# A change to a kernel

A Trainium2 kernel in raw Bass for eight cores. Each change is traced through the code before it is run; then its result is given, and at the end why.

## The inputs

The reference program's inputs, by name, type and shape, before any split over the cores:

~~~text
dense_ctx: float32 [1024, 16]
ids: int32 [1024, 39]
tbl_0: float32 [12500, 16]
tbl_1: float32 [1000, 16]
tbl_2: float32 [1250, 16]
tbl_3: float32 [12500, 16]
tbl_4: float32 [125000, 16]
tbl_5: float32 [1000, 16]
tbl_6: float32 [1000, 16]
tbl_7: float32 [12500, 16]
tbl_8: float32 [1250, 16]
tbl_9: float32 [12500, 16]
tbl_10: float32 [1000, 16]
tbl_11: float32 [12500, 16]
tbl_12: float32 [1250, 16]
tbl_13: float32 [1250, 16]
tbl_14: float32 [1000, 16]
tbl_15: float32 [1000, 16]
tbl_16: float32 [1000, 16]
tbl_17: float32 [1000, 16]
tbl_18: float32 [125000, 16]
tbl_19: float32 [12500, 16]
tbl_20: float32 [125000, 16]
tbl_21: float32 [1000, 16]
tbl_22: float32 [12500, 16]
tbl_23: float32 [12500, 16]
tbl_24: float32 [1250, 16]
tbl_25: float32 [125000, 16]
tbl_26: float32 [12500, 16]
tbl_27: float32 [125000, 16]
tbl_28: float32 [125000, 16]
tbl_29: float32 [12500, 16]
tbl_30: float32 [1250, 16]
tbl_31: float32 [125000, 16]
tbl_32: float32 [1250, 16]
tbl_33: float32 [1250, 16]
tbl_34: float32 [1000, 16]
tbl_35: float32 [1000, 16]
tbl_36: float32 [12500, 16]
tbl_37: float32 [1250, 16]
tbl_38: float32 [1000, 16]
W_top1: float32 [272, 512]
b_top1: float32 [512]
W_top2: float32 [512, 256]
b_top2: float32 [256]
W_top3: float32 [256, 1]
L0_rec_w0: float32 [1521, 128]
L0_rec_b0: float32 [128]
L0_rec_w1: float32 [4992, 128]
L0_rec_b1: float32 [128]
L0_rec_w2: float32 [4992, 128]
L0_rec_b2: float32 [128]
~~~

## The kernel

This version passes the check below.

~~~python
from contextlib import ExitStack
import concourse.bass as bass
from concourse import mybir
FIELDS, DIM, BATCH, MAPS = 39, 16, 1024, 128
CORES = 8
PART = 128
BATCH_C = BATCH // CORES
BATCH_T = PART // DIM
TILES = BATCH_C // BATCH_T
GROUP_TILES = (1, 1, 2, 3, 3, 3, 3)
GROUPS = len(GROUP_TILES)
FIRST = tuple(sum(GROUP_TILES[:g]) for g in range(GROUPS + 1))
GROUP_OF = tuple(g for g in range(GROUPS) for _ in range(GROUP_TILES[g]))
T_MAX = max(GROUP_TILES)
N_MAX = T_MAX * PART
DELTAS = FIELDS // 2 + 1
SHIFTS = 3
ROWS = SHIFTS * FIELDS
PAIR_K = -(-DELTAS // SHIFTS)
BLOCK_EXAMPLES = {1: (3, 3, 2), 2: (6, 6, 4), 3: (8, 8, 8)}
GATHER_B = tuple(BLOCK_EXAMPLES[t] for t in GROUP_TILES)
GATHER_C = tuple(max(b) for b in GATHER_B)
GATHER_0 = tuple(sum(GATHER_C[:g]) for g in range(GROUPS + 1))
GATHERS = GATHER_0[-1]
STORED = tuple(SHIFTS * c * DIM for c in GATHER_C)
GATHER_EARLY = GATHER_0[4] + 2
GATHER_TILE = (3, 3, 3, 3, 2, 3, 3, 2)
POOL_FOLDS = range(8, 13)
PAIR_FOLDS = 8
MOVED = 2
LAST = TILES - 1
WARM, WARM_PAIRS, WARM_END = 30, (1, 1, 0, 0), (1, 1)
LAST_SUMS = 6
SECOND_AT = PAIR_K * (SHIFTS - 1)
FIRST_AT = tuple(PAIR_K * r for r in range(SHIFTS))
SHIFT_COLS = SHIFTS * (FIELDS + SECOND_AT + PAIR_K - 1)
SEL_COLS = SHIFT_COLS + ROWS
STEPS_OF = {1: ((0, 2), (2, 4), (4, 7)), 2: ((0, 2), (2, 4), (4, 6), (6, 7)), 3: tuple((k, k + 1) for k in range(PAIR_K))}
STEPS = tuple(STEPS_OF[t] if g else STEPS_OF[2] for g, t in enumerate(GROUP_TILES))
STEP_0 = tuple(sum(len(s) for s in STEPS[:g]) for g in range(GROUPS + 1))
PAIR_BUFS = 4
PER = 4
CHUNKS = -(-FIELDS // PER)
BANKS = 4
ACT_CHUNKS = (0, 2, 4, 6, 8)
ACT_C = len(ACT_CHUNKS)
SUMS = 5
ACT_FIELDS = sum(min(PER, FIELDS - PER * c) for c in ACT_CHUNKS)
DVE_FIELDS = FIELDS - ACT_FIELDS
COLS = FIELDS + 1
HALF = COLS // 2
LAG = 2
HIDDEN1, HIDDEN2 = 512, 256
FOLD_C = 9
FIRST_LAYER_SLOTS = (None, None, (-2, 2, 3), (0, 2, 5), (4, 3, 5), (0, 3, 6), (0, 3, 6))
def width(c):
    return min(PER, FIELDS - PER * c)
def dve_steps(c):
    return sum(width(k) for k in range(c + 1) if k not in ACT_CHUNKS)
def sums(tile):
    return SUMS * tile - min(tile, PAIR_FOLDS)
def act_steps(c):
    return sum(1 for k in range(c + 1) if k in ACT_CHUNKS)
class Slots:
    def __init__(self, g):
        host = CHUNKS * FIRST[g - 1]
        last = CHUNKS * FIRST[g] - 1
        if g == 1:
            self.pair, self.mm = [-1, -1, 0], [2, 4, 5]
        else:
            start, step, to_mm = FIRST_LAYER_SLOTS[g]
            self.pair = [host + start + step * q for q in range(len(STEPS[g]))]
            self.mm = [at + to_mm for at in self.pair]
        self.turn = max(self.pair[-1] + 4, 4) if g == 1 else max(host + 2, self.pair[0] + 3)
        self.turned = self.turn + 1
        self.x1_high, self.x1_low = min(self.mm[-1] + 1, last), min(self.mm[-1] + 2, last)
        assert host <= self.turned and self.mm[-1] <= last and host <= self.x1_high
SLOTS = [(g, Slots(g)) for g in range(1, GROUPS)]
def wait(engine, sem, value):
    if value > 0:
        engine.wait_ge(sem, value)
def cin_kernel(nc, ids_f, table, select, dense_t, mask, fields, w0ab, b0, w1, b1, w2, b2,
               wt1, wtc, bt1, wt2, bt2, wt3, out):
    fp32, f32r, i32 = mybir.dt.float32, mybir.dt.float32r, mybir.dt.int32
    ALU, ACT = mybir.AluOpType, mybir.ActivationFunctionType
    ctx = ExitStack()
    with ctx:
        def sb(name, shape, dt=fp32):
            return ctx.enter_context(nc.sbuf_tensor(name, shape, dt))
        def pb(name, shape, dt=fp32):
            return ctx.enter_context(nc.psum_tensor(name, shape, dt))
        def sem(name):
            return ctx.enter_context(nc.semaphore(name))
        mask_sb = sb("mask_sb", [PART, BATCH_T])
        field_sel = sb("field_sel", [ROWS, FIELDS])
        w0_raw = sb("w0_raw", [ROWS, 2, PAIR_K * MAPS])
        w0_sum = sb("w0_sum", [ROWS, PAIR_K * MAPS])
        w1_hi = sb("w1_hi", [PART, FIELDS * MAPS], f32r)
        w1_lo = sb("w1_lo", [PART, FIELDS * MAPS], f32r)
        w2_sb = sb("w2_sb", [PART, FIELDS, MAPS])
        b0_col = sb("b0_col", [PART, 1])
        b1_row = sb("b1_row", [PART, MAPS])
        b2_col = sb("b2_col", [PART, 1])
        b2_16 = sb("b2_16", [PART, 1])
        wt1_sb = sb("wt1_sb", [PART, 2, HIDDEN1])
        wt1_ctx = sb("wt1_ctx", [DIM, HIDDEN1])
        wt2_sb = sb("wt2_sb", [PART, HIDDEN1 // PART, HIDDEN2])
        wt3_sb = sb("wt3_sb", [PART, HIDDEN2 // PART])
        bt1_col = sb("bt1_col", [PART, HIDDEN1 // PART])
        bt2_col = sb("bt2_col", [PART, HIDDEN2 // PART])
        dense_sb = sb("dense_sb", [DIM, BATCH_C])
        ids_sb = sb("ids_sb", [ROWS, 2, GATHERS], i32)
        idx = sb("idx", [ROWS, GATHERS], i32)
        emb = sb("emb", [ROWS, GATHERS * DIM])
        sel = sb("sel", [ROWS, SEL_COLS + SHIFTS])
        emb_first = sb("emb_first", [ROWS, MOVED, PART])
        warm = sb("warm", [PART, 512], mybir.dt.bfloat16)
        x0_dram = {g: nc.dram_tensor(f"x0_dram{g}", (2 * ROWS, STORED[g] // SHIFTS), fp32, kind="Internal").ap()
                   for g in range(MOVED, GROUPS)}
        x0_rep = [sb(f"x0_rep{h}", [ROWS, N_MAX]) for h in range(2)]
        x0_shift = [sb(f"x0_shift{h}", [ROWS, PAIR_K * max(STORED)]) for h in range(2)]
        x0_t = sb("x0_t", [PART, 2, T_MAX, COLS])
        pair = sb("pair", [ROWS, PAIR_BUFS, 512])
        x1_hi = [sb(f"x1_hi{h}", [PART, N_MAX], f32r) for h in range(2)]
        x1_lo = [sb(f"x1_lo{h}", [PART, N_MAX], f32r) for h in range(2)]
        act_part = sb("act_part", [PART, 2, ACT_FIELDS, MAPS])
        dve_part = sb("dve_part", [PART, 2, 2, MAPS])
        x2_t = sb("x2_t", [PART, 4, MAPS])
        x0_diag = sb("x0_diag", [PART, 2, T_MAX, COLS, BATCH_T])
        p_sb = sb("p_sb", [PART, COLS, BATCH_C])
        z = sb("z", [PART, BATCH_C])
        y_sb = sb("y_sb", [1, BATCH_C])
        hid1 = sb("hid1", [PART, HIDDEN1 // PART, BATCH_C])
        hid2 = sb("hid2", [PART, HIDDEN2 // PART, BATCH_C])
        w1_raw = p_sb[:, :, :].rearrange("p a b -> p (a b)")
        t_ps = pb("t_ps", [PART, BANKS, 512])
        top_ps = pb("top_ps", [PART, 512])
        x1_ps = pb("x1_ps", [PART, 512])
        p_ps = pb("p_ps", [PART, 512])
        sh_ps = pb("sh_ps", [PART, 512])
        s_ids = sem("s_ids")
        s_idx = sem("s_idx")
        s_emb = [sem(f"s_emb{g}") for g in range(GROUPS)]
        s_store = {g: sem(f"s_store{g}") for g in range(MOVED, GROUPS)}
        s_load = {g: sem(f"s_load{g}") for g in range(MOVED, GROUPS)}
        s_shift = {g: [sem(f"s_shift{g}_{h}") for h in range(2)] for g in range(MOVED, GROUPS)}
        s_sel = sem("s_sel")
        s_warm = sem("s_warm")
        s_first = [sem(f"s_first{g}") for g in range(MOVED)]
        s_moved = sem("s_moved")
        s_rep = sem("s_rep")
        s_w0 = sem("s_w0")
        s_const = sem("s_const")
        s_w1 = [sem(f"s_w1_{c}") for c in range(CHUNKS // 2)]
        s_late = sem("s_late")
        s_set = sem("s_set")
        s_w0sum = sem("s_w0sum")
        s_whi = sem("s_whi")
        s_wlo = sem("s_wlo")
        s_b2 = sem("s_b2")
        s_pair = sem("s_pair")
        s_mm0 = sem("s_mm0")
        s_xhi = sem("s_xhi")
        s_xlo = sem("s_xlo")
        s_turn = sem("s_turn")
        s_x0t = sem("s_x0t")
        s_t = sem("s_t")
        s_acc = sem("s_acc")
        s_fold = sem("s_fold")
        s_fold_pool = sem("s_fold_pool")
        s_fold_pair = sem("s_fold_pair")
        s_join = sem("s_join")
        s_act = sem("s_act")
        s_sum = sem("s_sum")
        s_x2 = sem("s_x2")
        s_diag = sem("s_diag")
        s_p = sem("s_p")
        s_pe = sem("s_pe")
        s_z2 = sem("s_z2")
        s_z = sem("s_z")
        s_last = sem("s_last")
        s_top = sem("s_top")
        s_hid_act = sem("s_hid_act")
        s_hid_dve = sem("s_hid_dve")
        s_y = sem("s_y")
        s_out = sem("s_out")
        block = ctx.enter_context(nc.Block())
        def pair_part(x, g, q):
            a, e = STEPS[g][q]
            return x[:, (STEP_0[g] + q) % PAIR_BUFS, 0:(e - a) * PART * GROUP_TILES[g]]
        def last_bank(half):
            return (p_ps[:, 0:HALF * BATCH_T], t_ps[:, BANKS - 1, 0:HALF * BATCH_T])[half]
        def moved_bank(g, q):
            if q is None:
                return top_ps[0:ROWS, 0:PART]
            a, e = STEPS[g][q]
            bank, at = ((t_ps[0:ROWS, q, :], 0) if g == 0 else (p_ps[0:ROWS, :], a) if e <= PER else
                        (sh_ps[0:ROWS, :], 0))
            return bank[:, at * PART:(at + e - a) * PART]
        def moved_count(g, q):
            before = sum(len(STEPS[h]) + 1 for h in range(g))
            return before + 2 + (q if g == 0 else max(q, 1))
        def first_columns(r):
            start = sum(GATHER_B[0][:r]) * DIM
            return slice(start, start + GATHER_B[0][r] * DIM)
        def gathered(g, r):
            return emb[:, GATHER_0[g] * DIM:GATHER_0[g] * DIM + GATHER_B[g][r] * DIM]
        def top_bank(m):
            return (top_ps[:, 0:BATCH_C], x1_ps[:, 0:BATCH_C], t_ps[:, 0, 0:BATCH_C], t_ps[:, 1, 0:BATCH_C],
                    t_ps[:, 2, 0:BATCH_C], t_ps[:, 3, 0:BATCH_C], p_ps[0:1, 0:BATCH_C])[m]
        def w1_piece(c):
            return 2 * c * PER, min(2 * (c + 1) * PER, FIELDS)
        def load_w1(engine, c):
            a, e = w1_piece(c)
            engine.dma_start(w1_raw[:, a * MAPS:e * MAPS].rearrange("p (i s) -> p i s", s=MAPS),
                             w1[:, a * MAPS:e * MAPS].rearrange("p (i s) -> p i s", s=MAPS)).then_inc(s_w1[c], 16)
        def w1_cols(c):
            return slice(c * PER * MAPS, min((c + 1) * PER, FIELDS) * MAPS)
        @block.sync
        def _(sp):
            sp.dma_start(ids_sb[:, :, :], ids_f).then_inc(s_ids, 16)
            sp.dma_start(w0_raw[:, :, :], w0ab).then_inc(s_w0, 16)
            consts = [(mask_sb[:, :], mask), (field_sel[:, :], fields),
                      (b0_col[:, :], b0.rearrange("(p a) -> p a", a=1)),
                      (b2_col[:, :], b2.rearrange("(p a) -> p a", a=1)),
                      (b1_row[:, :], b1.rearrange("(a s) -> a s", a=1).broadcast_to([PART, MAPS]))]
            for dst, src in consts:
                sp.dma_start(dst, src).then_inc(s_const, 16)
            def store(g):
                sp.wait_ge(s_emb[g], 16 * GATHER_C[g])
                n = GATHER_C[g] * DIM
                src = emb[:, GATHER_0[g] * DIM:GATHER_0[g] * DIM + n]
                for row in (0, ROWS):
                    sp.dma_start(x0_dram[g][row:row + ROWS, :], src).then_inc(s_store[g], 16)
            def load(g):
                sp.wait_ge(s_store[g], 16 * 2)
                sp.wait_ge(s_pair, STEP_0[g - 1])
                sp.wait_ge(s_turn, g - 1)
                n, row = GROUP_TILES[g] * PART, STORED[g]
                src = bass.AP(x0_dram[g].tensor, FIRST_AT[0] * row, [[row, FIELDS], [PAIR_K * row, SHIFTS], [1, n]])
                sp.dma_start(x0_rep[g % 2][:, 0:n], src).then_inc(s_load[g], 16)
                for a, e in ((0, 2), (2, PAIR_K)):
                    src = bass.AP(x0_dram[g].tensor, (SECOND_AT + a) * row,
                                  [[row, FIELDS], [0, SHIFTS], [1, (e - a) * row]])
                    sp.dma_start(x0_shift[g % 2][:, a * row:e * row], src).then_inc(s_shift[g][a > 0], 16)
            sp.wait_ge(s_w0sum, 1)
            load_w1(sp, 1)
            sp.wait_ge(s_emb[0], 16 * GATHER_C[0])
            load_w1(sp, 2)
            sp.wait_ge(s_emb[1], 16 * GATHER_C[1])
            for c in range(3, CHUNKS // 2):
                load_w1(sp, c)
            for g in range(MOVED, 5):
                store(g)
                load(g)
            late = [(w2_sb[:, :, :], w2.rearrange("p (i s) -> p i s", s=MAPS)),
                    (wt1_sb[:, :, :], wt1.rearrange("p (k m) -> p k m", m=HIDDEN1)),
                    (wt1_ctx[:, :], wtc),
                    (wt2_sb[:, :, :], wt2.rearrange("p (k m) -> p k m", m=HIDDEN2)),
                    (wt3_sb[:, :], wt3),
                    (bt1_col[:, :], bt1),
                    (bt2_col[:, :], bt2),
                    (dense_sb[:, :], dense_t)]
            for dst, src in late:
                sp.dma_start(dst, src).then_inc(s_late, 16)
            for g in range(5, GROUPS):
                store(g)
                load(g)
            sp.wait_ge(s_y, 1)
            sp.dma_start(out.rearrange("n a -> a n"), y_sb[:, :]).then_inc(s_out, 16)
            sp.wait_ge(s_out, 16)
        @block.gpsimd
        def _(pool):
            def gather(q):
                g = next(g for g in range(GROUPS) if q < GATHER_0[g + 1])
                rows = len(GATHER_B[g]) * FIELDS
                pool.indirect_dma_start(emb[0:rows, q * DIM:(q + 1) * DIM], None, table,
                                        bass.IndirectOffsetOnAxis(ap=idx[0:rows, q:q + 1], axis=0)).then_inc(s_emb[g], 16)
            def sum_parts(tile):
                u = act_part[:, tile % 2, :, :]
                def add(step, to, of, count):
                    if step:
                        pool.wait_ge(s_sum, sums(tile) + step)
                    pool.tensor_tensor(u[:, to:to + count, :], u[:, to:to + count, :], u[:, of:of + count, :],
                                       ALU.add).then_inc(s_sum, 1)
                if tile in POOL_FOLDS:
                    pool.wait_ge(s_act, ACT_C * tile + 3)
                    pool.tensor_tensor(u[:, 4:8, :], u[:, 4:8, :], u[:, 8:12, :], ALU.add).then_inc(s_fold_pool, 1)
                    pool.wait_ge(s_fold_pool, tile - POOL_FOLDS.start + 1)
                else:
                    pool.wait_ge(s_fold, tile + 1 - len([t for t in POOL_FOLDS if t < tile]))
                if tile < PAIR_FOLDS:
                    pool.wait_ge(s_fold_pair, tile + 1)
                    add(0, 4, 12, 4)
                    at = 1
                else:
                    pool.wait_ge(s_act, ACT_C * tile + 4)
                    add(0, 4, 12, 4)
                    pool.wait_ge(s_act, ACT_C * tile + 5)
                    add(1, 4, 16, 4)
                    at = 2
                add(at, 4, 6, 2)
                add(at + 1, 2, 4, 2)
                pool.wait_ge(s_join, tile + 1)
                add(at + 2, 0, 2, 2)
                pool.wait_ge(s_sum, sums(tile + 1))
                wait(pool, s_p, tile - 3)
                pool.tensor_tensor(x2_t[:, tile % 4, :], u[:, 0, :], u[:, 1, :], ALU.add).then_inc(s_x2, 1)
            pool.wait_ge(s_idx, 1)
            for q in range(GATHER_EARLY):
                gather(q)
            for tile in range(LAST):
                sum_parts(tile)
                at = GATHER_EARLY + sum(GATHER_TILE[:tile])
                for q in range(at, GATHER_EARLY + sum(GATHER_TILE[:tile + 1])):
                    gather(q)
        @block.scalar
        def _(act):
            def w1_high(c):
                act.wait_ge(s_w1[c // 2], 16)
                act.activation(w1_hi[:, w1_cols(c)], w1_raw[:, w1_cols(c)], ACT.Copy).then_inc(s_whi, 1)
            def block_out(g):
                r = SHIFTS - 1
                act.wait_ge(s_emb[g], 16 * GATHER_C[g])
                if g == 0:
                    act.wait_ge(s_sel, 16)
                act.activation(emb_first[:, g, first_columns(r)], gathered(g, r), ACT.Copy,
                               scale=sel[:, SEL_COLS + r:SEL_COLS + r + 1]).then_inc(s_first[g], 1)
            def rep_out(g):
                act.wait_ge(s_moved, moved_count(g, 0) - (1 if g == 0 else 2))
                act.activation(x0_rep[g][:, 0:PART], moved_bank(g, None), ACT.Copy).then_inc(s_rep, 1)
            def x0t_out(g):
                act.wait_ge(s_turn, g + 1)
                if g == 0:
                    act.wait_ge(s_set, 1)
                else:
                    wait(act, s_acc, DVE_FIELDS * FIRST[g - 1])
                    wait(act, s_act, ACT_C * FIRST[g - 1])
                    wait(act, s_diag, BATCH_T * (g - 1))
                t = GROUP_TILES[g]
                src = sh_ps[:, 0:t * FIELDS].rearrange("p (t r) -> p t r", t=t)
                act.activation(x0_t[:, g % 2, 0:t, 0:FIELDS], src, ACT.Copy).then_inc(s_x0t, 1)
            def diagonal(g, batch):
                if batch == 0:
                    act.wait_ge(s_x0t, g + 1)
                    if g >= 2:
                        act.wait_ge(s_p, FIRST[g - 1])
                t = GROUP_TILES[g]
                act.activation(x0_diag[:, g % 2, 0:t, :, batch], x0_t[:, g % 2, 0:t, :], ACT.Copy,
                               scale=mask_sb[:, batch:batch + 1]).then_inc(s_diag, 1)
            def x1_high(g):
                act.wait_ge(s_mm0, STEP_0[g + 1])
                if g >= 2:
                    act.wait_ge(s_t, CHUNKS * FIRST[g - 1])
                n = PART * GROUP_TILES[g]
                act.activation(x1_hi[g % 2][:, 0:n], x1_ps[:, 0:n], ACT.Identity, bias=b0_col[:, :]).then_inc(s_xhi, 1)
            def scale_chunk(tile, c):
                g = GROUP_OF[tile]
                t = tile - FIRST[g]
                act.wait_ge(s_t, CHUNKS * tile + c + 1)
                if c == ACT_CHUNKS[0]:
                    act.wait_ge(s_x0t, g + 1)
                    wait(act, s_x2, tile - 1)
                for w in range(width(c)):
                    i = PER * c + w
                    ins = act.activation(act_part[:, tile % 2, PER * ACT_CHUNKS.index(c) + w, :],
                                         t_ps[:, (CHUNKS * tile + c) % BANKS, w * MAPS:(w + 1) * MAPS],
                                         ACT.Copy, scale=x0_t[:, g % 2, t, i:i + 1])
                ins.then_inc(s_act, 1)
            def p_out(tile):
                act.wait_ge(s_p, tile + 1)
                if tile == 0:
                    act.wait_ge(s_wlo, CHUNKS)
                b = BATCH_T * tile
                act.activation(p_sb[:, :, b:b + BATCH_T],
                               p_ps[:, 0:COLS * BATCH_T].rearrange("p (i b) -> p i b", b=BATCH_T),
                               ACT.Copy).then_inc(s_pe, 1)
            def p_out_last(half):
                act.wait_ge(s_p, TILES + half)
                act.activation(p_sb[:, half * HALF:(half + 1) * HALF, BATCH_T * LAST:BATCH_C],
                               last_bank(half).rearrange("p (i b) -> p i b", b=BATCH_T), ACT.Copy).then_inc(s_pe, 1)
            def top_out(m):
                act.wait_ge(s_top, m + 1)
                if m < 4:
                    act.activation(hid1[:, m, :], top_bank(m), ACT.Relu, bias=bt1_col[:, m:m + 1]).then_inc(s_hid_act, 1)
                elif m < 6:
                    act.activation(hid2[:, m - 4, :], top_bank(m), ACT.Relu,
                                   bias=bt2_col[:, m - 4:m - 3]).then_inc(s_hid_act, 1)
                else:
                    act.activation(y_sb[:, :], top_bank(m), ACT.Copy).then_inc(s_y, 1)
            act.dma_start(sel[:, :], select).then_inc(s_sel, 16)
            load_w1(act, 0)
            block_out(0)
            w1_high(0)
            rep_out(0)
            block_out(1)
            for c in range(1, 3):
                w1_high(c)
            act.wait_ge(s_const, 16 * 5)
            x1_high(0)
            x0t_out(0)
            w1_high(3)
            rep_out(1)
            for c in range(4, 6):
                w1_high(c)
            act.activation(b2_16[:, :], b2_col[:, :], ACT.Copy, scale=float(DIM)).then_inc(s_b2, 1)
            for tile in range(TILES):
                g = GROUP_OF[tile]
                for c in range(CHUNKS):
                    at, sg = CHUNKS * tile + c, (tile - FIRST[g]) * CHUNKS + c
                    for h, slots in SLOTS:
                        if at == slots.x1_high:
                            x1_high(h)
                    if c in ACT_CHUNKS:
                        scale_chunk(tile, c)
                    if tile == 0 and 6 + 2 * c < CHUNKS:
                        w1_high(6 + 2 * c)
                        w1_high(7 + 2 * c)
                    for h, slots in SLOTS:
                        if at == slots.turned:
                            x0t_out(h)
                    if GROUP_TILES[g] == 1:
                        if sg < BATCH_T:
                            diagonal(g, sg)
                    elif sg % 2 == 1 and sg // 2 < BATCH_T:
                        diagonal(g, sg // 2)
                    if c == 4 and tile >= LAG:
                        p_out(tile - LAG)
            p_out(LAST - 1)
            act.wait_ge(s_late, 16 * 8)
            for half in range(2):
                p_out_last(half)
            act.wait_ge(s_z2, 1)
            act.wait_ge(s_b2, 1)
            act.activation(z[:, :], sh_ps[:, 0:BATCH_C], ACT.Identity, bias=b2_16[:, :]).then_inc(s_z, 1)
            for m in (0, 2, 4, 6):
                top_out(m)
        @block.tensor
        def _(pe):
            def chunk(tile, c):
                g = GROUP_OF[tile]
                t = tile - FIRST[g]
                seq = CHUNKS * tile + c
                if tile == 0:
                    pe.wait_ge(s_wlo, c + 1)
                if c == 0 and t == 0:
                    pe.wait_ge(s_xlo, g + 1)
                if seq >= BANKS:
                    back_tile, back_c = divmod(seq - BANKS, CHUNKS)
                    if back_c in ACT_CHUNKS:
                        pe.wait_ge(s_act, ACT_C * back_tile + act_steps(back_c))
                    else:
                        pe.wait_ge(s_acc, DVE_FIELDS * back_tile + dve_steps(back_c))
                cols = slice(c * PER * MAPS, (c * PER + width(c)) * MAPS)
                dst = t_ps[:, seq % BANKS, 0:width(c) * MAPS]
                hi, lo = (x[g % 2][:, t * PART:(t + 1) * PART] for x in (x1_hi, x1_lo))
                pe.matmul(dst, hi, w1_hi[:, cols], start=True, stop=False)
                pe.matmul(dst, hi, w1_lo[:, cols], start=False, stop=False)
                pe.matmul(dst, lo, w1_hi[:, cols], start=False, stop=True).then_inc(s_t, 1)
            def layer0(g, q):
                n = PART * GROUP_TILES[g]
                pe.wait_ge(s_pair, STEP_0[g] + q + 1)
                if q == 0:
                    wait(pe, s_xlo, g)
                dst = x1_ps[:, 0:n]
                a, e = STEPS[g][q]
                for k in range(a, e):
                    ins = pe.matmul(dst, w0_sum[:, k * MAPS:(k + 1) * MAPS],
                                    pair_part(pair, g, q)[:, (k - a) * n:(k - a + 1) * n],
                                    start=(k == 0), stop=(k == PAIR_K - 1))
                ins.then_inc(s_mm0, 1)
            def turn_x0(g):
                if g < MOVED:
                    pe.wait_ge(s_rep, g + 1)
                    wait(pe, s_pair, STEP_0[g + 1] if g else 0)
                else:
                    pe.wait_ge(s_load[g], 16)
                wait(pe, s_x0t, g)
                for t in range(GROUP_TILES[g]):
                    ins = pe.matmul(sh_ps[:, t * FIELDS:(t + 1) * FIELDS],
                                    x0_rep[g % 2][:, t * PART:(t + 1) * PART], field_sel[:, :],
                                    start=True, stop=True)
                ins.then_inc(s_turn, 1)
            def products(tile):
                g = GROUP_OF[tile]
                t = tile - FIRST[g]
                pe.wait_ge(s_x2, tile + 1)
                pe.wait_ge(s_diag, BATCH_T * (g + 1))
                wait(pe, s_pe, tile)
                pe.matmul(p_ps[:, 0:COLS * BATCH_T], x2_t[:, tile % 4, :],
                          x0_diag[:, g % 2, t, :, :].rearrange("p i b -> p (i b)"), start=True, stop=True).then_inc(s_p, 1)
            def products_last():
                g = GROUP_OF[LAST]
                t = LAST - FIRST[g]
                pe.wait_ge(s_diag, BATCH_T * (g + 1))
                pe.wait_ge(s_pe, LAST)
                own = (dve_part[:, LAST % 2, 0, :], dve_part[:, LAST % 2, 1, :])
                pe.wait_ge(s_acc, DVE_FIELDS * TILES)
                for half in range(2):
                    fields = x0_diag[:, g % 2, t, half * HALF:(half + 1) * HALF, :].rearrange("p i b -> p (i b)")
                    for n, part in enumerate(own):
                        pe.matmul(last_bank(half), part, fields, start=(n == 0), stop=False)
                pe.wait_ge(s_last, LAST_SUMS)
                for half in range(2):
                    fields = x0_diag[:, g % 2, t, half * HALF:(half + 1) * HALF, :].rearrange("p i b -> p (i b)")
                    pe.matmul(last_bank(half), act_part[:, LAST % 2, 4, :], fields, start=False,
                              stop=True).then_inc(s_p, 1)
            def move(g):
                if g == 0:
                    pe.wait_ge(s_sel, 16)
                pe.wait_ge(s_first[g], SHIFTS)
                wait(pe, s_x0t, g)
                for q in (None,) + tuple(range(len(STEPS[g]))):
                    dst = moved_bank(g, q)
                    starts = (SHIFT_COLS,) if q is None else tuple(SHIFTS * (SECOND_AT + k) for k in range(*STEPS[g][q]))
                    for n, at in enumerate(starts):
                        ins = pe.matmul(dst[:, n * PART:(n + 1) * PART], sel[:, at:at + ROWS], emb_first[:, g, :],
                                        start=True, stop=True)
                    ins.then_inc(s_moved, 1)
            def keep_warm(count, bank):
                for _ in range(count):
                    pe.matmul(bank, warm[:, 0:PART], warm[:, :], start=True, stop=True)
            def layer2():
                pe.wait_ge(s_pe, TILES)
                for i in range(FIELDS):
                    if i == HALF:
                        pe.wait_ge(s_pe, TILES + 1)
                    ins = pe.matmul(sh_ps[:, 0:BATCH_C], w2_sb[:, i, :], p_sb[:, i, :], start=(i == 0),
                                    stop=(i == FIELDS - 1))
                ins.then_inc(s_z2, 1)
            def top1_context(m):
                pe.matmul(top_bank(m), wt1_ctx[:, m * PART:(m + 1) * PART], dense_sb[:, :], start=True, stop=False)
            def top1_linear(m):
                pe.matmul(top_bank(m), wt1_sb[:, 0, m * PART:(m + 1) * PART], p_sb[:, FIELDS, :], start=False, stop=False)
            def top1_cross(m):
                pe.matmul(top_bank(m), wt1_sb[:, 1, m * PART:(m + 1) * PART], z[:, :], start=False,
                          stop=True).then_inc(s_top, 1)
            def hidden_done(m):
                pe.wait_ge(s_hid_act if m % 2 == 0 else s_hid_dve, m // 2 + 1)
            def top2(m):
                for k in range(4):
                    if m == 4:
                        hidden_done(k)
                    ins = pe.matmul(top_bank(m), wt2_sb[:, k, (m - 4) * PART:(m - 3) * PART], hid1[:, k, :],
                                    start=(k == 0), stop=(k == 3))
                ins.then_inc(s_top, 1)
            def top3():
                for k in range(2):
                    hidden_done(4 + k)
                    ins = pe.matmul(top_bank(6), wt3_sb[:, k:k + 1], hid2[:, k, :], start=(k == 0), stop=(k == 1))
                ins.then_inc(s_top, 1)
            pe.wait_ge(s_warm, 1)
            keep_warm(WARM, p_ps[:, :])
            move(0)
            for q in range(len(STEPS[0])):
                pe.wait_ge(s_w0sum, 1)
                keep_warm(WARM_PAIRS[q], p_ps[:, :])
                layer0(0, q)
            pe.wait_ge(s_const, 16 * 5)
            turn_x0(0)
            for tile in range(TILES):
                for c in range(CHUNKS):
                    at = CHUNKS * tile + c
                    chunk(tile, c)
                    if at == 0:
                        move(1)
                    for h, slots in SLOTS:
                        if at == slots.turn:
                            turn_x0(h)
                        for q in range(len(STEPS[h])):
                            if at == slots.mm[q]:
                                layer0(h, q)
                    if c == 2 and tile >= LAG:
                        products(tile - LAG)
            products(LAST - 1)
            pe.wait_ge(s_late, 16 * 8)
            pe.wait_ge(s_act, ACT_C * LAST + act_steps(6))
            pe.wait_ge(s_acc, DVE_FIELDS * LAST + dve_steps(7))
            for m in range(4):
                top1_context(m)
            pe.wait_ge(s_act, ACT_C * TILES)
            keep_warm(WARM_END[0], t_ps[:, 2, :])
            products_last()
            keep_warm(WARM_END[1], t_ps[:, 2, :])
            layer2()
            for m in range(4):
                top1_linear(m)
            pe.wait_ge(s_z, 1)
            for m in range(4):
                top1_cross(m)
            for m in (4, 5):
                top2(m)
            top3()
        @block.vector
        def _(dve):
            def blocks_out(g):
                dve.wait_ge(s_emb[g], 16 * GATHER_C[g])
                if g == 0:
                    dve.wait_ge(s_sel, 16)
                for r in range(SHIFTS - 1):
                    dve.tensor_scalar(emb_first[:, g, first_columns(r)], gathered(g, r),
                                      sel[:, SEL_COLS + r:SEL_COLS + r + 1], None, op0=ALU.mult).then_inc(s_first[g], 1)
            def pair_product(g, q):
                a, e = STEPS[g][q]
                n = PART * GROUP_TILES[g]
                wait(dve, s_mm0, STEP_0[g] + q + 1 - PAIR_BUFS)
                if g < MOVED:
                    dve.wait_ge(s_moved, moved_count(g, q))
                    if q == 0:
                        dve.wait_ge(s_rep, g + 1)
                    second = moved_bank(g, q).rearrange("p (k n) -> p k n", n=n)
                else:
                    if q == 0:
                        dve.wait_ge(s_load[g], 16)
                    dve.wait_ge(s_shift[g][e > 2], 16)
                    second = x0_shift[g % 2][:, a * STORED[g]:e * STORED[g]].rearrange("p (k n) -> p k n", k=e - a)[:, :, 0:n]
                first = x0_rep[g % 2][:, 0:n].rearrange("p (k n) -> p k n", k=1).broadcast_to([ROWS, e - a, n])
                dve.tensor_tensor(pair_part(pair, g, q).rearrange("p (k n) -> p k n", n=n), first, second,
                                  ALU.mult).then_inc(s_pair, 1)
            def x1_low(g):
                n = PART * GROUP_TILES[g]
                dve.wait_ge(s_xhi, g + 1)
                dve.scalar_tensor_tensor(out=x1_lo[g % 2][:, 0:n], in0=x1_ps[:, 0:n], scalar=b0_col[:, :],
                                         in1=x1_hi[g % 2][:, 0:n].bitcast(fp32), op0=ALU.add,
                                         op1=ALU.subtract).then_inc(s_xlo, 1)
            def w1_low(c):
                dve.wait_ge(s_whi, c + 1)
                cols = w1_cols(c)
                dve.tensor_tensor(w1_lo[:, cols], w1_raw[:, cols], w1_hi[:, cols].bitcast(fp32),
                                  ALU.subtract).then_inc(s_wlo, 1)
            def sum_last(step):
                u = act_part[:, LAST % 2, :, :]
                out, other, chunks = ((u[:, 5:8, :], u[:, 1:4, :], 2), (u[:, 4:8, :], u[:, 8:12, :], 3),
                                      (u[:, 4:8, :], u[:, 12:16, :], 4), (u[:, 4:8, :], u[:, 16:20, :], 5),
                                      (u[:, 4:6, :], u[:, 6:8, :], 5), (u[:, 4, :], u[:, 5, :], 5))[step]
                dve.wait_ge(s_act, ACT_C * LAST + chunks)
                wait(dve, s_last, step)
                dve.tensor_tensor(out, out, other, ALU.add).then_inc(s_last, 1)
            def top_out(m):
                dve.wait_ge(s_top, m + 1)
                out, bias = (hid1[:, m, :], bt1_col[:, m:m + 1]) if m < 4 else (hid2[:, m - 4, :], bt2_col[:, m - 4:m - 3])
                dve.tensor_scalar(out, top_bank(m), bias, 0.0, op0=ALU.add, op1=ALU.max).then_inc(s_hid_dve, 1)
            def add_chunk(tile, c):
                g = GROUP_OF[tile]
                t = tile - FIRST[g]
                dve.wait_ge(s_t, CHUNKS * tile + c + 1)
                if dve_steps(c) == width(c):
                    dve.wait_ge(s_x0t, g + 1)
                    dve.wait_ge(s_act, ACT_C * tile + 1)
                for w in range(width(c)):
                    step = dve_steps(c) - width(c) + w
                    acc = dve_part[:, tile % 2, step % 2, :]
                    src = t_ps[:, (CHUNKS * tile + c) % BANKS, w * MAPS:(w + 1) * MAPS]
                    x0 = x0_t[:, g % 2, t, PER * c + w:PER * c + w + 1]
                    if step == 0:
                        other = b1_row[:, :]
                    elif step == 1:
                        other = act_part[:, tile % 2, 0, :]
                    else:
                        other = acc
                        dve.wait_ge(s_acc, DVE_FIELDS * tile + step - 1)
                    dve.scalar_tensor_tensor(out=acc, in0=src, scalar=x0, in1=other,
                                             op0=ALU.mult, op1=ALU.add).then_inc(s_acc, 1)
            def fold(tile):
                dve.wait_ge(s_act, ACT_C * tile + 3)
                u = act_part[:, tile % 2, :, :]
                dve.tensor_tensor(u[:, 4:8, :], u[:, 4:8, :], u[:, 8:12, :], ALU.add).then_inc(s_fold, 1)
            def fold_pair(tile):
                dve.wait_ge(s_act, ACT_C * (tile + 1))
                u = act_part[:, tile % 2, :, :]
                dve.tensor_tensor(u[:, 12:16, :], u[:, 12:16, :], u[:, 16:20, :], ALU.add).then_inc(s_fold_pair, 1)
            def join(tile):
                dve.wait_ge(s_acc, DVE_FIELDS * (tile + 1))
                dve.tensor_tensor(act_part[:, tile % 2, 0, :], dve_part[:, tile % 2, 0, :],
                                  dve_part[:, tile % 2, 1, :], ALU.add).then_inc(s_join, 1)
            dve.memset(warm[:, :], 1.0).then_inc(s_warm, 1)
            dve.wait_ge(s_ids, 16)
            dve.tensor_tensor(idx[:, :], ids_sb[:, 0, :], ids_sb[:, 1, :], ALU.add).then_inc(s_idx, 1)
            dve.memset(x0_t[:, :, :, FIELDS:COLS], 1.0).then_inc(s_set, 1)
            dve.wait_ge(s_w0, 16)
            dve.tensor_tensor(w0_sum[:, :], w0_raw[:, 0, :], w0_raw[:, 1, :], ALU.add).then_inc(s_w0sum, 1)
            blocks_out(0)
            for q in range(len(STEPS[0])):
                pair_product(0, q)
            blocks_out(1)
            for c in range(2):
                w1_low(c)
            dve.wait_ge(s_const, 16 * 5)
            x1_low(0)
            w1_low(2)
            for q in range(2):
                pair_product(1, q)
            w1_low(3)
            w1_low(4)
            for tile in range(TILES):
                for c in range(CHUNKS):
                    at = CHUNKS * tile + c
                    if tile == 0 and c % 2 == 0 and 5 + c // 2 < CHUNKS:
                        w1_low(5 + c // 2)
                    for h, slots in SLOTS:
                        if at == slots.x1_low:
                            x1_low(h)
                    if c not in ACT_CHUNKS:
                        add_chunk(tile, c)
                    if tile == LAST:
                        for step in range(LAST_SUMS):
                            if c == (3, 5, 7, 9, 9, 9)[step]:
                                sum_last(step)
                    elif c == FOLD_C and tile not in POOL_FOLDS:
                        fold(tile)
                    if c == 0 and tile:
                        if tile <= PAIR_FOLDS:
                            fold_pair(tile - 1)
                        join(tile - 1)
                    for h, slots in SLOTS:
                        for q in range(len(STEPS[h])):
                            if at == slots.pair[q]:
                                pair_product(h, q)
            dve.wait_ge(s_late, 16 * 8)
            for m in (1, 3, 5):
                top_out(m)
def kernel(**inputs):
    import numpy as np
    import concourse.bacc as bacc
    from concourse.bass_utils import run_bass_kernel_spmd
    nc = bacc.Bacc("TRN2", target_bir_lowering=False, num_devices=CORES)
    shared = {}
    def dram(name, a):
        a = np.ascontiguousarray(a)
        shared[name] = a
        return nc.dram_tensor(name, a.shape, mybir.dt.from_np(a.dtype), kind="ExternalInput").ap()
    examples = np.zeros((SHIFTS, GATHERS), np.int64)
    for g in range(GROUPS):
        for c in range(GATHER_C[g]):
            start = FIRST[g] * BATCH_T
            for r, n in enumerate(GATHER_B[g]):
                examples[r, GATHER_0[g] + c] = start + min(c, n - 1)
                start += n
    examples = np.tile(examples, (FIELDS, 1))
    field_of = np.repeat(np.arange(FIELDS), SHIFTS)[:, None]
    tables = [np.asarray(inputs[f"tbl_{f}"]) for f in range(FIELDS)]
    first_row = np.cumsum([0] + [t.shape[0] for t in tables[:-1]]).astype(np.int32)
    base = np.repeat(first_row[field_of], GATHERS, axis=1)
    mask = np.repeat(np.eye(BATCH_T, dtype=np.float32), DIM, axis=0)
    w0 = np.asarray(inputs["L0_rec_w0"]).reshape(FIELDS, FIELDS, MAPS)
    w0ab = np.zeros((FIELDS, SHIFTS, 2, PAIR_K, MAPS), np.float32)
    field = np.arange(FIELDS)
    for r in range(SHIFTS):
        for k in range(PAIR_K):
            i, j, delta = (field + FIRST_AT[r]) % FIELDS, (field + SECOND_AT + k) % FIELDS, SECOND_AT + k - FIRST_AT[r]
            if delta < DELTAS:
                w0ab[:, r, 0, k] = w0[i, j]
                if delta:
                    w0ab[:, r, 1, k] = w0[j, i]
    w0ab = w0ab.reshape(ROWS, 2, PAIR_K * MAPS)
    select = np.zeros((FIELDS, SHIFTS, SEL_COLS + SHIFTS), np.float32)
    for m in range(SHIFT_COLS):
        select[m // SHIFTS % FIELDS, :, m] = 1
    for r in range(SHIFTS):
        for f in range(FIELDS):
            select[(f + FIRST_AT[r]) % FIELDS, :, SHIFT_COLS + f * SHIFTS + r] = 1
        select[:, r, SEL_COLS + r] = 1
    select = select.reshape(ROWS, SEL_COLS + SHIFTS)
    fields = np.zeros((ROWS, FIELDS), np.float32)
    fields[np.arange(FIELDS) * SHIFTS, np.arange(FIELDS)] = 1
    ids = np.asarray(inputs["ids"]).reshape(CORES, BATCH_C, FIELDS)
    dense = np.asarray(inputs["dense_ctx"]).reshape(CORES, BATCH_C, DIM)
    per_core = [{"ids_f": np.stack([ids[c][examples, field_of], base], axis=1),
                 "dense_t": np.ascontiguousarray(dense[c].T)} for c in range(CORES)]
    args = [nc.dram_tensor("ids_f", (ROWS, 2, GATHERS), mybir.dt.int32, kind="ExternalInput").ap(),
            dram("table", np.concatenate(tables, axis=0)),
            dram("select", select),
            nc.dram_tensor("dense_t", (DIM, BATCH_C), mybir.dt.float32, kind="ExternalInput").ap(),
            dram("mask", mask), dram("fields", fields), dram("w0ab", w0ab)]
    def by_row(a, of):
        return a.reshape(-1, of, a.shape[-1]).transpose(1, 0, 2).reshape(of, -1)
    for name in ("L0_rec_b0", "L0_rec_w1", "L0_rec_b1", "L0_rec_w2", "L0_rec_b2", "W_top1", "b_top1", "W_top2",
                 "b_top2", "W_top3"):
        a = np.asarray(inputs[name])
        if name in ("b_top1", "b_top2", "W_top3"):
            a = a.reshape(-1, PART).T
        if name in ("L0_rec_w1", "L0_rec_w2", "W_top2"):
            a = by_row(a, PART)
        if name == "W_top1":
            args.append(dram(name, by_row(a[0:2 * PART], PART)))
            name, a = "W_top1_context", a[2 * PART:]
        args.append(dram(name, a))
    out = nc.dram_tensor("out_0", (BATCH_C, 1), mybir.dt.float32, kind="ExternalOutput").ap()
    cin_kernel(nc, *args, out)
    r = run_bass_kernel_spmd(nc, [{**shared, **mine} for mine in per_core], core_ids=list(range(CORES)))
    return np.concatenate([r.results[c]["out_0"] for c in range(CORES)], axis=0)
~~~

## The check

Each version is built for the chip and then run in the instruction-level simulator with its race detector on. The run must end, and the outputs must be finite and agree with the reference within bounds. A version can fail by a data race, a semaphore race, a deadlock, NaN or inf, wrong values, a read of memory that it has not written, or a refusal by the build. The simulator fills memory that was never written with NaN and refuses most reads of bytes that still belong to an earlier tile. The race detector takes semaphore waits and drains, with what follows from them, as order. Queue order serves between TensorE's matmuls and transposes, except in the row-tile case below; on another engine it does not order a compute instruction's write after an earlier compute instruction's read, whatever the distance. It also counts as data races, when nothing orders them, two engines on one PSUM bank and 32-partition quadrant, reads included; two matmuls from different row tiles of one tiling mode into one bank and quadrant; and two Pool instructions in which different Q7 cores both read or both write the same 16 partitions, the cores being counted from each operand's start partition. A wait on an engine's compute instruction covers its earlier compute instructions. Most reads of SBUF or PSUM bytes last written under another tensor's name are refused, padding included.

## Change 1, to the kernel above

~~~diff
--- before.py
+++ after.py
@@ -29,7 +29,7 @@
 PAIR_FOLDS = 8
 MOVED = 2
 LAST = TILES - 1
-WARM, WARM_PAIRS, WARM_END = 30, (1, 1, 0, 0), (1, 1)
+WARM, WARM_PAIRS, WARM_END = 0, (0, 0, 0, 0), (1, 1)
 LAST_SUMS = 6
 SECOND_AT = PAIR_K * (SHIFTS - 1)
 FIRST_AT = tuple(PAIR_K * r for r in range(SHIFTS))
@@ -66,7 +66,7 @@
         host = CHUNKS * FIRST[g - 1]
         last = CHUNKS * FIRST[g] - 1
         if g == 1:
-            self.pair, self.mm = [-1, -1, 0], [2, 4, 5]
+            self.pair, self.mm = [-1, 0, 0], [4, 5, 6]
         else:
             start, step, to_mm = FIRST_LAYER_SLOTS[g]
             self.pair = [host + start + step * q for q in range(len(STEPS[g]))]
@@ -220,6 +220,7 @@
         def _(sp):
             sp.dma_start(ids_sb[:, :, :], ids_f).then_inc(s_ids, 16)
             sp.dma_start(w0_raw[:, :, :], w0ab).then_inc(s_w0, 16)
+            load_w1(sp, 1)
             consts = [(mask_sb[:, :], mask), (field_sel[:, :], fields),
                       (b0_col[:, :], b0.rearrange("(p a) -> p a", a=1)),
                       (b2_col[:, :], b2.rearrange("(p a) -> p a", a=1)),
@@ -244,10 +245,8 @@
                                   [[row, FIELDS], [0, SHIFTS], [1, (e - a) * row]])
                     sp.dma_start(x0_shift[g % 2][:, a * row:e * row], src).then_inc(s_shift[g][a > 0], 16)
             sp.wait_ge(s_w0sum, 1)
-            load_w1(sp, 1)
+            load_w1(sp, 2)
             sp.wait_ge(s_emb[0], 16 * GATHER_C[0])
-            load_w1(sp, 2)
-            sp.wait_ge(s_emb[1], 16 * GATHER_C[1])
             for c in range(3, CHUNKS // 2):
                 load_w1(sp, c)
             for g in range(MOVED, 5):
@@ -390,19 +389,17 @@
                     act.activation(y_sb[:, :], top_bank(m), ACT.Copy).then_inc(s_y, 1)
             act.dma_start(sel[:, :], select).then_inc(s_sel, 16)
             load_w1(act, 0)
+            w1_high(0)
+            w1_high(1)
             block_out(0)
-            w1_high(0)
+            w1_high(2)
             rep_out(0)
-            block_out(1)
-            for c in range(1, 3):
+            for c in range(3, 6):
                 w1_high(c)
             act.wait_ge(s_const, 16 * 5)
             x1_high(0)
             x0t_out(0)
-            w1_high(3)
-            rep_out(1)
-            for c in range(4, 6):
-                w1_high(c)
+            block_out(1)
             act.activation(b2_16[:, :], b2_col[:, :], ACT.Copy, scale=float(DIM)).then_inc(s_b2, 1)
             for tile in range(TILES):
                 g = GROUP_OF[tile]
@@ -413,9 +410,10 @@
                             x1_high(h)
                     if c in ACT_CHUNKS:
                         scale_chunk(tile, c)
-                    if tile == 0 and 6 + 2 * c < CHUNKS:
-                        w1_high(6 + 2 * c)
-                        w1_high(7 + 2 * c)
+                    if tile == 0 and c < 4:
+                        w1_high(6 + c)
+                    if at == 1:
+                        rep_out(1)
                     for h, slots in SLOTS:
                         if at == slots.turned:
                             x0t_out(h)
@@ -562,7 +560,7 @@
                 for c in range(CHUNKS):
                     at = CHUNKS * tile + c
                     chunk(tile, c)
-                    if at == 0:
+                    if at == 1:
                         move(1)
                     for h, slots in SLOTS:
                         if at == slots.turn:
@@ -679,24 +677,23 @@
             dve.memset(x0_t[:, :, :, FIELDS:COLS], 1.0).then_inc(s_set, 1)
             dve.wait_ge(s_w0, 16)
             dve.tensor_tensor(w0_sum[:, :], w0_raw[:, 0, :], w0_raw[:, 1, :], ALU.add).then_inc(s_w0sum, 1)
+            w1_low(0)
             blocks_out(0)
+            w1_low(1)
             for q in range(len(STEPS[0])):
                 pair_product(0, q)
-            blocks_out(1)
-            for c in range(2):
-                w1_low(c)
+            w1_low(2)
+            w1_low(3)
             dve.wait_ge(s_const, 16 * 5)
             x1_low(0)
-            w1_low(2)
-            for q in range(2):
-                pair_product(1, q)
-            w1_low(3)
+            blocks_out(1)
             w1_low(4)
+            w1_low(5)
             for tile in range(TILES):
                 for c in range(CHUNKS):
                     at = CHUNKS * tile + c
-                    if tile == 0 and c % 2 == 0 and 5 + c // 2 < CHUNKS:
-                        w1_low(5 + c // 2)
+                    if tile == 0 and 1 <= c <= 4:
+                        w1_low(5 + c)
                     for h, slots in SLOTS:
                         if at == slots.x1_low:
                             x1_low(h)
~~~

### Trace

1. The diff, hunk by hunk.
 - `WARM, WARM_PAIRS` become 0: 32 PE matmuls into `p_ps` go.
 - Group 1 slots: `pair` from `[-1, -1, 0]` to `[-1, 0, 0]`, `mm` to `[4, 5, 6]`.
 - SP: `load_w1(sp, 1)` moves up, `load_w1(sp, 2)` comes after `s_w0sum`, and the wait on `s_emb[1]` goes.
 - Act: `w1_high` calls, `block_out(1)` and `rep_out(1)` are reordered; `rep_out(1)` now sits at slot 1.
 - PE: `move(1)` goes from slot 0 to slot 1.
 - DVE: `w1_low` calls and `blocks_out(1)` are reordered; `for q in range(2): pair_product(1, q)` is removed.

2. Warm-up. With count 0, `keep_warm` issues nothing, and `s_warm` is still incremented by the memset. Does anything read the `p_ps` data that warming wrote? The first reader is `pair_product(1, ·)`, after `move(1)` writes those columns with `start=True`. Nothing depends on the removed data.

3. Slots for group 1. `host = 0`, `last = 9`. `turn = max(0 + 4, 4) = 4`, `turned = 5`, `x1_high = min(7, 9) = 7`, `x1_low = 8`. The assertions hold: 0 <= 5, 6 <= 9, 0 <= 7.

4. SP loads. `s_w1[1]` is filled with no wait, `s_w1[2]` after `s_w0sum`, `s_w1[3]` and `s_w1[4]` after `s_emb[0]`. Each has its own semaphore, and each piece is loaded once. `store(2)` still waits for its own `s_emb[2]`, so the removed `s_emb[1]` wait guarded no read on SP.

5. Act start. `w1_high(0)` and `(1)` wait for `s_w1[0]`, which Act's own queue loads; `(2)`, `(3)` for `s_w1[1]`; `(4)`, `(5)` for `s_w1[2]`. In the tile 0 loop, c = 0..3 gives `w1_high(6..9)`. The order 0..9 is complete, so `s_whi` counts match pieces.

6. DVE start. `w1_low(0)` needs `s_whi` 1, `w1_low(1)` needs 2; both Act copies come before `block_out(0)`, so no cycle with `move(0)`, which needs `s_first[0]` at 3. `w1_low` runs 0..5 before the loop and 6..9 at c = 1..4: ten in all.

7. Bank reuse. `w1_low(0)` now precedes the reads of `t_ps` by `pair_product(0, q)`. Could `chunk(0, 0)` overwrite a bank still being read? PE issues `layer0(0, 3)` first, which waits `s_pair` 4, so all four reads have finished. `move(1)` writes `top_ps` after `rep_out(0)` read it: `turn_x0(0)` waited `s_rep` 1. It writes `sh_ps` after `wait(pe, s_x0t, g)`. These close.

8. Counts of `move(1)`. `STEPS[1]` is `((0, 2), (2, 4), (4, 7))` and `before = 5`. The `top_ps` part brings `s_moved` to 6, then q = 0, 1, 2 bring 7, 8, 9. `rep_out(1)` waits 8 - 2 = 6; `pair_product(1, 0)` and `(1, 1)` wait 8, `(1, 2)` waits 9.

9. Which call now issues `pair_product(1, 0)`? The loop issues one where `at == slots.pair[q]`, with `at` from 0 up. `pair[0]` is -1, so the loop never does. The former host of the -1 entries was the explicit `for q in range(2)`, removed by this diff; the printed start of DVE now goes `x1_low(0)`, `blocks_out(1)`, `w1_low(4)`, `w1_low(5)`, loop. At slot 0 only `pair_product(1, 1)` and `(1, 2)` run. Step q = 0 of group 1 is missing.

10. Waits that go with it. `if q == 0: dve.wait_ge(s_rep, g + 1)` was the only DVE wait on `s_rep` 2. Now `pair_product(1, 1)` reads `x0_rep[1][:, 0:128]` after `wait(dve, s_mm0, 2)` and `s_moved` 8 only. The writer is Act's `act.activation(x0_rep[g][:, 0:PART], ...)` in `rep_out(1)`, issued at slot 1 after `w1_high(7)`.

11. Does `s_moved` 8 imply that write? PE raises it inside `move(1)`, which waits `s_first[1]` at 3 and `s_x0t` 1. Act's increment of `s_first[1]` comes from `block_out(1)`, before the loop and so before `rep_out(1)`. `turn_x0(1)`, the one PE wait on `s_rep` 2, comes later at slot 4. No chain leads from `rep_out(1)` to the read, nor from the read to `rep_out(1)`. The engines run independently and only semaphores order them, as the Trainium skill's architecture overview states. This is an unordered write and read of `x0_rep[1]` on every schedule. If DVE arrives first, the bytes were never written.

12. Which arrives first? With a cold array, PE takes about 2.6 µs for chunks 0 and 1, then the five small fp32 matmuls for `s_moved` 8. Act spends four scaled copies, two 512-column `w1_high` copies and `rep_out(1)`. The two arrive near each other, so the unwritten read is possible but not certain.

13. Further effect. After slot 0, `s_pair` is 4 + 2 = 6. At slot 4 PE's `turn_x0(1)` waits `s_pair` at `STEP_0[2]` = 7. `s_t` stands at 5 then. DVE's `add_chunk(0, 5)` waits `s_t` 6 and Act's `scale_chunk(0, 6)` waits 7. The next `pair_product`, `(2, 0)`, is at slot 8, behind `add_chunk(0, 5)`. PE, DVE and Act wait on each other for ever. This too is certain, but both sides of the access pair of step 11 execute before it: `rep_out(1)` needs only `s_moved` 6 and the loads, and DVE's read needs only 8.

14. Weighing. Two certain faults come from the one lost call: the unordered accesses to `x0_rep[1]` around slots 0 and 1, and the hang of PE at slot 4. The first is met earlier in the run, so a race detector that checks accesses as they occur should report it before the simulator stalls. A hang is the next likeliest report, and an unwritten or NaN read the third, if DVE wins. The forecast is a data race.

Verdict before the run: it fails with a data race (chance of passing: 2 in 100).

### Result

The version read memory that it had not written, or went out of bounds.

~~~text
RuntimeError: Attempt to read data for sbuf tensor x0_rep1 (id: 31) accessed memory that's uninitialized
~~~

## Trying a fix

Steps 9 to 11 found it: `x0_rep1` in the message is `x0_rep[1]`, read by `pair_product(1, 1)` without the `s_rep` 2 wait of the lost `pair_product(1, 0)`. Restoring that call before the loop, where the entry -1 places it, also supplies the `s_pair` 7 of step 13.

~~~diff
--- before.py
+++ after.py
@@ -690,4 +690,5 @@
             w1_low(4)
             w1_low(5)
+            pair_product(1, 0)
             for tile in range(TILES):
                 for c in range(CHUNKS):
~~~

The restored call waits for `s_moved` 8 and `s_rep` 2 before any read of `x0_rep[1]`, and `s_pair` reaches 7 for `turn_x0(1)`. The new risk is a cycle before DVE's loop. `move(1)` needs only `s_wlo` 2, `s_xlo` 1, `s_first[1]` 3 and `s_x0t` 1, all supplied earlier, and Act reaches `rep_out(1)` without DVE's loop. A hidden fault among the other moved calls remains possible, but their counts and bank reuses check out. Chance of passing: 93 in 100.

The patched version passed the check.

The run confirms that restoring `pair_product(1, 0)` before the loop cures the fault; the patched version was not run on a chip. Nothing of the change is given up. `[0, 0, 0]` in `self.pair` would give DVE the same order, since slot 0 holds no other DVE work. The forecast's "`move(1)` needs only" is too narrow: PE also waits earlier for `s_pair` 4 and `s_rep` 1, both supplied.

## Why change 1 failed

The deciding rule comes from the code: `dve.wait_ge(s_rep, g + 1)` stands under `if q == 0`, so steps 1 and 2 rely on step 0 having been issued ahead of them on the same engine. Before the change, `for q in range(2): pair_product(1, q)` served the -1 entries and made that wait.

A chip would be harmed too (not run). The Trainium skill's architecture overview says that engines are ordered only by semaphores, and `turn_x0(1)` would never get its 7 on `s_pair`.

The trace in hindsight. Steps 9 to 11 reach the cause. Step 14 went wrong: "a race detector that checks accesses as they occur should report it before the simulator stalls". It ranked the unwritten read third, although a read that comes before the write is refused on the spot.

Step 12, "The two arrive near each other", added up no Act time and charged PE with chunk 0, which Act also awaits. From `s_t` 1, PE needs one chunk, about 1.3 µs at the cold bf16 rate, and five 128-column matmuls. By the Trainium skill's ScalarE figures, Act's four scaled copies and two 512-column copies take roughly 2.2 µs before `rep_out(1)`. Step 12 also left out `diagonal(0, 0)`, a 40-column scaled copy that Act issues at the end of slot 0, which adds about 0.2 µs. That is a rough estimate, since the bf16 rate stands in for the float32r and fp32 matmuls, but it leaned towards DVE reading first.

Step 13's hang follows from the code (not run), but Act would stop earlier than stated, at slot 5 in `x0t_out(1)` on `s_turn` 2, not at `scale_chunk(0, 6)`.

To carry over. When a change removes calls made before a loop, check that every table entry they served is still reached by the loop, and list the waits that only the lost call made. When a read has lost its wait, time both queues: if the reader arrives first at memory with no earlier write, expect an uninitialized read.
